# A change to a kernel

A Trainium2 kernel in raw Bass. Each change is traced through the code before it is run; then its result is given, and at the end why.

## The inputs

From the reference program:

~~~python
kernel_name = 'mk_cond_seq_d2_seqx_r8_9f6b7b'
~~~

The reference program's inputs, by name, type and shape:

~~~text
x: float32 [128, 32, 128]
cond_1024: float32 [128, 128]
L0_cond_Wqkv: float32 [128, 384]
L0_cond_bqkv: float32 [384]
L0_cond_Wproj: float32 [128, 128]
L0_cond_bproj: float32 [128]
L0_cond_W1: float32 [128, 512]
L0_cond_b1: float32 [512]
L0_cond_W2: float32 [512, 128]
L0_cond_b2: float32 [128]
L0_cond_Wt: float32 [128, 768]
L0_cond_bt: float32 [768]
L0_cond_g1: float32 [128]
L0_cond_be1: float32 [128]
L0_cond_g2: float32 [128]
L0_cond_be2: float32 [128]
L1_cond_norm1_w: float32 [128]
L1_cond_film1_w: float32 [128, 256]
L1_cond_film1_b: float32 [256]
L1_cond_q_w: float32 [128, 128]
L1_cond_q_b: float32 [128]
L1_cond_k_w: float32 [128, 128]
L1_cond_k_b: float32 [128]
L1_cond_v_w: float32 [128, 128]
L1_cond_v_b: float32 [128]
L1_cond_proj_w: float32 [128, 128]
L1_cond_proj_b: float32 [128]
L1_cond_norm2_w: float32 [128]
L1_cond_film2_w: float32 [128, 256]
L1_cond_film2_b: float32 [256]
L1_cond_mlp_w1: float32 [128, 512]
L1_cond_mlp_b1: float32 [512]
L1_cond_mlp_w2: float32 [512, 128]
L1_cond_mlp_b2: float32 [128]
~~~

## The kernel

This version passes the check below. Parts that the changes do not touch are left out, as marked.

~~~python
from contextlib import ExitStack
import concourse.bass as bass
from concourse import mybir
F32 = mybir.dt.float32
ALU = mybir.AluOpType
ACT = mybir.ActivationFunctionType
AX_X = mybir.AxisListType.X
P = 128
D = 128
NB = 128
L = 32
H, HD = 16, 8
FF = 512
NC = FF // P
TB = P // L
NT = NB * L // P
TG = 4
NG = NT // TG
GB = TG * TB
GN = TG * P
HQ = 4
VW = HD + 1
OW = H * VW
SCALE0 = HD ** -0.5
SCALE1 = D ** -0.5
OFF_BLOCK = -1.0e30
W_NAMES = [("Wt", 6 * D), ("film1", 2 * D), ("film2", 2 * D), ("Wproj", D), ("v1", D), ("proj1", D),
           ("Wqkv", 3 * D), ("W1_0", FF), ("W2_0", FF), ("q1", D), ("k1", D), ("W1_1", FF), ("W2_1", FF)]
W_AT, W_ALL = {}, 0
# ... lines 30 to 32 left out
C_NAMES = [("bt", 6), ("g1", 1), ("be1", 1), ("g2", 1), ("be2", 1), ("bq", 1), ("bk", 1), ("bv", 1), ("b1_0", NC),
           ("n1", 1), ("n2", 1), ("f1b", 2), ("f2b", 2), ("q1b", 1), ("k1b", 1), ("v1b", 1), ("b1_1", NC)]
C_AT, C_ALL = {}, 0
# ... lines 36 to 38 left out
R_NAMES = ["gate0", "gate1", "bproj0", "b2_0", "bproj1", "b2_1"]
def build(nc, x, cond, weights, columns, rows, out):
    with ExitStack() as ctx:
        def sb(name, shape):
            return ctx.enter_context(nc.sbuf_tensor(name, shape, F32))
        def sem(name):
            return ctx.enter_context(nc.semaphore(name))
        gates_d = nc.dram_tensor("gates_scratch", [NB, 2 * D], F32, kind="Internal").ap()
        values_d = nc.dram_tensor("values_scratch", [2, GN, OW], F32, kind="Internal").ap()
        X = sb("X", [P, NT, D])
        gate = sb("gate", [P, NT, 2 * D])
        W = sb("W", [P, W_ALL])
# ... lines 51 to 54 left out
        A, B = sb("A", [D, 4 * NB]), sb("B", [D, 4 * NB])
        t_mul, one_plus = sb("t_mul", [D, NB]), sb("one_plus", [D, 8])
        gate_b = sb("gate_b", [NB, 2 * D])
        vT, wvp, bcol = sb("vT", [D, D]), sb("wvp", [D, D]), sb("bcol", [D, 2, D])
        q_bias, k_bias, r_sums, r_mask = sb("q_bias", [D, 1]), sb("k_bias", [D, HQ]), sb("r_sums", [D, H]), sb("r_mask", [D, HQ])
        ident, mask, minus_half = (
            sb("ident", [P, P]), sb("mask", [P, P]), sb("minus_half", [P, TG]))
        kind = sb("kind", [P, 3, 4 * NG])
        stats, mv = sb("stats", [P, TG, 6]), sb("mv", [P, TG, 2])
        v_sb, mk, rstd, shift = (sb(n, [P, 2, TG]) for n in ("v_sb", "mk", "rstd", "shift"))
# ... lines 65 to 67 left out
        Qs = sb("Qs", [P, 2, GN])
        Vs = sb("Vs", [P, 2, TG * OW])
        Qx = sb("Qx", [P, 2, GB, HQ, L])
        Kx = sb("Kx", [P, 2, HQ, GN])
# ... lines 72 to 74 left out
        Ss, St = sb("Ss", [P, 2, GN]), sb("St", [P, 2, GN])
        PT = sb("PT", [P, TG, GN])
        rden, On, OTs = sb("rden", [P, 2, 2 * H]), sb("On", [P, 2, GN]), sb("OTs", [P, 2, GN])
        xg, yG, gb = sb("xg", [P, 2, GN]), sb("yG", [P, GN]), sb("gb", [P, GN])
        max1, nmax1 = sb("max1", [P, TG]), sb("nmax1", [P, 2, TG])
        den1, rden1 = sb("den1", [P, 2, TG]), sb("rden1", [P, TG])
        gT = Qx[:, :, :, :, :].rearrange("p v (n b) a t -> p v n (b a t)", n=NC)
        bank = [ctx.enter_context(nc.psum_tensor(f"bank{i}", [P, 512], F32)) for i in range(8)]
        hT_ps, y_ps = bank[0], bank[1]
        x_in = [sem(f"x_in{i}") for i in range(5)]
        cond_in, col_in, row_in, wt_in, wrest_in, wmlp_in = (sem(n) for n in ("cond_in", "col_in", "row_in", "wt_in", "wrest_in", "wmlp_in"))
# ... lines 86 to 92 left out
        stats_done, mv_done, v_ready, rstd_ready = sem("stats_done"), sem("mv_done"), sem("v_ready"), sem("rstd_ready")
        pool_chain, dve_chain = sem("pool_chain"), sem("dve_chain")
        xhat_ready, hT_ready, hA_ready, h_ready = (
            sem(n) for n in ("xhat_ready", "hT_ready", "hA_ready", "h_ready"))
        gb_ready, xg_ready, y_ready, y_used, x_updated = (
            sem(n) for n in ("gb_ready", "xg_ready", "y_ready", "y_used", "x_updated"))
# ... lines 99 to 105 left out
            sem(n) for n in ("s_ready", "smax_ready", "st_ready", "pt_ready", "pv_done"))
        s_used = [sem(f"s_used{i}") for i in range(2)]
        rden_ready, o_used, ot_ready, ot_moved = (sem(n) for n in ("rden_ready", "o_used", "ot_ready", "ot_moved"))
        qkv1_ready, qkv1_moved, s1_ready, s1_masked, max1_ready, sm1_ready, p1_ready, p1T_ready, p1T_moved, rden1_ready = (
            sem(n) for n in ("qkv1_ready", "qkv1_moved", "s1_ready", "s1_masked", "max1_ready", "sm1_ready", "p1_ready", "p1T_ready",
                             "p1T_moved", "rden1_ready"))
        u_ready, g_ready = sem("u_ready"), sem("g_ready")
        out_done = sem("out_done")
        def w(name, i=0, n=D):
            at = W_AT[name][0] + i * n
            return W[:, at:at + n]
        def c(name, i=0):
            at = C_AT[name][0] + i
            return col[:, at:at + 1]
        def r(name):
            return row[:, R_NAMES.index(name), :]
        def by_tile(ap):
            return ap.rearrange("p (t d) -> p t d", t=TG)
        def by_seq(ap):
            return ap.rearrange("p (b t) -> p b t", t=L)
        def wait(eng, s, n):
            if not isinstance(n, int) or n > 0:
                eng.wait_ge(s, n)
        def group_steps(eng, step, first=1, turns=3):
            for g in range(first):
                step(g, g % 2)
            with eng.Fori(0, turns) as i:
                step(i * 2 + first, first % 2)
                step(i * 2 + first + 1, (first + 1) % 2)
            for g in range(first + 2 * turns, NG):
                step(g, g % 2)
        def known(g, low, high):
            return not isinstance(g, int) or low <= g < high
        def x_group(gg):
            if isinstance(gg, int):
                g = gg % NG
                return slice(g * TG, (g + 1) * TG)
            return bass.ds(((gg) % NG) * TG, TG)
        def x_tile(gg, t):
            if isinstance(gg, int):
                return slice((gg % NG) * TG + t, (gg % NG) * TG + t + 1)
            return bass.ds((gg % NG) * TG + t, 1)
        def seqs(gg):
            if isinstance(gg, int):
                return slice(gg * GB, (gg + 1) * GB)
            return bass.ds(gg * GB, GB)
        def one(gg):
            return slice(gg, gg + 1) if isinstance(gg, int) else bass.ds(gg, 1)
        block = ctx.enter_context(nc.Block())
        @block.sync
        def _(sp):
# ... lines 157 to 207 left out
            for half in range(2):
                sp.wait_ge(x_updated, 4 * NG + 1 + half)
                tiles = slice(NT - TG + 2 * half, NT - TG + 2 * half + 2)
                sp.dma_start(ov[:, tiles, :], X[:, tiles, :]).then_inc(out_done, 16)
            sp.wait_ge(out_done, 16 * (NG + 1))
        @block.gpsimd
        def _(pool):
            pool.memset(ident[:, :], 0.0)
            pool.memset(minus_half[:, :], -0.5).then_inc(pool_chain, 1)
            pool.wait_ge(pool_chain, 1)
            pool.affine_select(out=ident[:, :], in_=ident[:, :], compare_op=ALU.not_equal, fill=1.0, base=0,
                               pattern=[[-1, P]], channel_multiplier=1).then_inc(consts_ready, 1)
            def power(gg, p):
                pool.wait_ge(v_ready, gg + 1)
                wait(pool, xhat_ready, gg - 1)
                pool.tensor_tensor(rstd[:, p, :], v_sb[:, p, :], minus_half[:, :], ALU.pow).then_inc(pool_chain, 1)
                pool.wait_ge(pool_chain, gg + 2)
                pool.tensor_tensor(shift[:, p, :], mk[:, p, :], rstd[:, p, :], ALU.mult).then_inc(rstd_ready, 1)
            def add_shift(gg, p, phase=0, g=-1):
                pool.wait_ge(hA_ready, gg + 1)
                if phase == 0:
                    wait(pool, qkv_ready, 3 * (g + 1))
                elif phase == 2:
                    pool.wait_ge(qkv1_ready, 3 * (g + 1))
                else:
                    pool.wait_ge(u_ready, NC * ((phase // 2) * NG + g + 1))
                pool.tensor_tensor(by_seq(h[:, p, :]), by_seq(hA[:, p, :]),
                                   B[:, seqs(gg)].unsqueeze(2).broadcast_to([P, GB, L]), ALU.add).then_inc(h_ready, 1)
# ... lines 236 to 241 left out
            def keep(phase, g, p):
                gg = phase * NG + g
                bias = r(["bproj0", "b2_0", "bproj1", "b2_1"][phase]).unsqueeze(1).broadcast_to([P, TG, D])
                wait(pool, x_updated, gg)
                if phase < 2:
                    wait(pool, xg_ready, gg)
                    pool.tensor_tensor(by_tile(gb[:, :]), gate[:, x_group(g), D * phase:D * (phase + 1)], bias,
                                       ALU.mult).then_inc(gb_ready, 1)
                    pool.wait_ge(gb_ready, gg + 1)
                    pool.tensor_tensor(by_tile(xg[:, p, :]), by_tile(gb[:, :]), X[:, x_group(g), :],
                                       ALU.add).then_inc(xg_ready, 1)
                else:
                    pool.tensor_tensor(by_tile(xg[:, p, :]), X[:, x_group(g), :], bias, ALU.add).then_inc(xg_ready, 1)
            def add_gated(phase, g, p):
                gg = phase * NG + g
                pool.wait_ge(y_used, gg + 2)
                at = x_group(g) if isinstance(g, int) else bass.ds((gg + NG) % NG * TG, TG)
                pool.tensor_tensor(X[:, at, :], by_tile(yG[:, :]), by_tile(xg[:, p, :]), ALU.add).then_inc(x_updated, 1)
# ... lines 260 to 270 left out
            def attention0(g, p):
# ... lines 272 to 283 left out
                if first:
# ... lines 285 to 288 left out
                    keep(0, g, p)
            def scale_rows(gg, p):
                pool.wait_ge(rstd_ready, gg + 1)
                if isinstance(gg, int) and gg == 2 * NG + 3:
                    pool.wait_ge(hT_ready, gg)
                else:
                    pool.wait_ge(hT_ready, gg - 1)
                at = x_group(gg % NG) if isinstance(gg, int) else bass.ds(gg % NG * TG, TG)
                pool.tensor_tensor(by_tile(xhat[:, p, :]), X[:, at, :],
                                   rstd[:, p, :].unsqueeze(2).broadcast_to([P, TG, D]), ALU.mult).then_inc(xhat_ready, 1)
            def attention1(g, p):
                power(2 * NG + g + 3, 1 - p)
                scale_rows(2 * NG + g + 3, 1 - p)
                if isinstance(g, int) and g == 0:
                    add_gated(1, 7, 1)
                keep(2, g, p)
                add_shift(2 * NG + g + 2, p, 2, g)
            def mlp(phase):
                def step(g, p):
                    gg = phase * NG + g
                    first = isinstance(g, int) and g == 0
                    if phase == 1 and first:
                        power(gg + 3, 1 - p)
                        pool.wait_ge(gates_in[2], 16 * TB)
                        keep(1, 0, 0)
                        add_gated(0, 7, 1)
                        add_shift(gg + 2, p, phase, g)
                        return
                    if phase == 1 or known(g, 0, 6):
                        add_shift(gg + 2, p, phase, g)
                    if phase == 1 or known(g, 0, 5):
                        power(gg + 3, 1 - p)
                    if phase == 1:
                        add_gated(1, g - 1, 1 - p)
                    keep(phase, g, p)
                return step
# ... lines 325 to 329 left out
        def _(dve):
            links = [0]
            def link(ins):
                links[0] += 1
                ins.then_inc(dve_pre, 1)
                dve.wait_ge(dve_pre, links[0])
# ... lines 336 to 338 left out
            dve.memset(kind[:, 1, 2 * NG:], 0.0)
            dve.memset(kind[:, 2, 0:2 * NG], 1e-5)
            dve.memset(kind[:, 2, 2 * NG:], 1e-6)
            dve.memset(Vs[:, :, :], 1.0)
            link(dve.memset(mask[:, :], OFF_BLOCK))
            for b in range(TB):
                last = dve.memset(mask[L * b:L * (b + 1), L * b:L * (b + 1)], 0.0)
            link(last)
            dve.wait_ge(consts_ready, 1)
            link(dve.tensor_reduce(r_sums[:, :], ident[:, :].rearrange("p (n d) -> p n d", d=HD), AX_X, ALU.add))
            link(dve.tensor_reduce(r_mask[:, :], r_sums[:, :].rearrange("p (a r) -> p r a", a=HQ), AX_X, ALU.add))
            def row_stats(gg, tiles=range(TG)):
                for t in tiles:
                    last = dve.bn_stats(stats[:, t, :], X[:, x_tile(gg, t), :])
                if tiles[-1] == TG - 1:
                    last.then_inc(stats_done, 1)
            def aggregate(gg, p, layer0=False):
                for t in range(TG):
                    last = dve.bn_aggr(mv[:, t, :], stats[:, t, :])
                last.then_inc(mv_done, 1)
                dve.wait_ge(mv_done, gg + 1)
                wait(dve, rstd_ready, gg - 1)
                if layer0:
                    dve.tensor_scalar(mk[:, p, :], mv[:, :, 0], -1.0, None, ALU.mult).then_inc(dve_chain, 1)
                    dve.tensor_scalar(v_sb[:, p, :], mv[:, :, 1], 1e-5, None, ALU.add).then_inc(v_ready, 1)
                    return
                dve.scalar_tensor_tensor(out=sqm[:, :], in0=mv[:, :, 0], scalar=kind[:, 0, one(gg)], in1=mv[:, :, 0],
                                         op0=ALU.mult, op1=ALU.mult).then_inc(dve_chain, 1)
                dve.tensor_scalar(mk[:, p, :], mv[:, :, 0], kind[:, 1, one(gg)], None, ALU.mult)
                dve.wait_ge(dve_chain, gg + 1)
                dve.scalar_tensor_tensor(out=v_sb[:, p, :], in0=sqm[:, :], scalar=kind[:, 2, one(gg)], in1=mv[:, :, 1],
                                         op0=ALU.add, op1=ALU.add).then_inc(v_ready, 1)
            def modulate(gg, p, stats_of=None):
                if stats_of is not None:
                    dve.wait_ge(stats_done, stats_of + 1)
                dve.wait_ge(hT_ready, gg + 1)
                wait(dve, h_ready, gg - 1)
                dve.tensor_tensor(by_seq(hA[:, p, :]), by_seq(hT_ps[:, :]),
                                  A[:, seqs(gg)].unsqueeze(2).broadcast_to([P, GB, L]), ALU.mult).then_inc(hA_ready, 1)
            def update(phase, g, p):
                gg = phase * NG + g
                if phase == 2:
                    dve.wait_ge(p1_ready, g + 1)
                    dve.reciprocal(rden1[:, :], den1[:, p, :]).then_inc(rden1_ready, 1)
                    dve.wait_ge(rden1_ready, g + 1)
                dve.wait_ge(y_ready, gg + 1)
                if phase < 2:
                    dve.wait_ge(x_updated, gg + 1)
                    dve.tensor_tensor(by_tile(yG[:, :]), by_tile(y_ps[:, :]), gate[:, x_group(g), D * phase:D * (phase + 1)],
                                      ALU.mult).then_inc(y_used, 1)
                elif phase == 2:
                    dve.wait_ge(xg_ready, gg + 1)
                    for t in range(TG):
                        last = dve.scalar_tensor_tensor(
                            out=X[:, x_tile(g, t), :], in0=y_ps[:, P * t:P * (t + 1)], scalar=rden1[:, t:t + 1],
                            in1=xg[:, p, P * t:P * (t + 1)], op0=ALU.mult, op1=ALU.add)
                    last.then_inc(x_updated, 1)
                else:
                    dve.wait_ge(xg_ready, gg + 1)
                    dve.tensor_tensor(X[:, x_group(g), :], by_tile(y_ps[:, :]), by_tile(xg[:, p, :]),
                                      ALU.add).then_inc(x_updated, 1)
            def row_max(g, t):
                if t % 2 == 0:
                    dve.wait_ge(s_ready, 4 * g + t + 1)
                    S = bank[4]
                else:
                    dve.wait_ge(s_copied, 2 * g + t // 2 + 1)
                    S = Sc
# ... lines 407 to 416 left out
            def o_bank(half):
                return bank[6 + half][:, 0:2 * OW].rearrange("p (n w) -> p n w", w=VW)
            def invert_sums(g, half):
                dve.wait_ge(pv_done, 4 * g + 2 * half + 2)
                dve.reciprocal(rden[:, half, :].unsqueeze(2), o_bank(half)[:, :, HD:VW]).then_inc(rden_ready, 1)
            def normalise(g, p, half):
                dve.wait_ge(rden_ready, 2 * g + half + 1)
                dve.tensor_tensor(On[:, p, 2 * P * half:2 * P * (half + 1)].rearrange("p (n d) -> p n d", d=HD),
                                  o_bank(half)[:, :, 0:HD], rden[:, half, :].unsqueeze(2).broadcast_to([P, 2 * H, HD]),
                                  ALU.mult).then_inc(o_used, 1)
            def softmax1(g, p, stats_of=None):
                dve.wait_ge(s1_ready, g + 1)
                dve.tensor_tensor(by_tile(Ss[:, p, :]), by_tile(bank[7][:, :]),
                                  mask[:, :].unsqueeze(1).broadcast_to([P, TG, P]), ALU.add).then_inc(s1_masked, 1)
                if stats_of is not None:
                    row_stats(stats_of, (0, 1))
                dve.wait_ge(s1_masked, g + 1)
                dve.tensor_reduce(max1[:, :], by_tile(Ss[:, p, :]), AX_X, ALU.max).then_inc(max1_ready, 1)
                if stats_of is not None:
                    row_stats(stats_of, (2, 3))
                    dve.wait_ge(stats_done, stats_of + 1)
                dve.wait_ge(max1_ready, g + 1)
                dve.tensor_scalar(nmax1[:, p, :], max1[:, :], -SCALE1, None, ALU.mult).then_inc(sm1_ready, 1)
            def first_stats(gg):
                dve.wait_ge(x_in[gg], 16)
                row_stats(gg)
                dve.wait_ge(stats_done, gg + 1)
                aggregate(gg, gg % 2, True)
            dve.wait_ge(condT_ready, 1)
# ... lines 446 to 507 left out
            def attention0(g, p):
# ... lines 509 to 529 left out
                if not first:
                    if p == 0:
                        dve.wait_ge(gates_in[1], 16 * TB)
                    update(0, g - 1, 1 - p)
                if known(g, 0, NG - 1):
                    turn(g + 1, 0)
                    row_max(g + 1, 1)
                if first:
                    dve.wait_ge(gates_in[0], 16 * TB)
            def mlp(phase):
                def step(g, p):
                    gg = phase * NG + g
                    if isinstance(g, int) and g == 0:
                        if phase == 1:
                            invert_sums(7, 1)
                            normalise(7, 1, 1)
                        else:
                            softmax1(7, 1)
                            update(2, 6, 0)
                    first = isinstance(g, int) and g == 0
                    if phase < 3 or known(g, 0, 5):
                        row_stats(gg + 3)
                    if first and phase == 1:
                        dve.wait_ge(stats_done, gg + 4)
                        aggregate(gg + 3, 1)
                        update(0, 7, 1)
                        dve.wait_ge(gates_in[2], 16 * TB)
                        modulate(gg + 2, p)
                    elif phase < 3 or known(g, 0, 5):
                        modulate(gg + 2, p, gg + 3)
                        aggregate(gg + 3, 1 - p)
                    elif g < 6:
                        modulate(gg + 2, p)
                    if first and phase == 3:
                        update(2, 7, 1)
                    elif not first:
                        update(phase, g - 1, 1 - p)
                return step
            def attention1(g, p):
                if known(g, 1, NG):
                    softmax1(g - 1, 1 - p, 2 * NG + g + 3)
                else:
                    row_stats(2 * NG + g + 3)
                    dve.wait_ge(stats_done, 2 * NG + g + 4)
                aggregate(2 * NG + g + 3, 1 - p)
                if isinstance(g, int) and g == 0:
                    update(1, 7, 1)
                if known(g, 2, NG):
                    update(2, g - 2, p)
                modulate(2 * NG + g + 2, p)
            group_steps(dve, attention0)
            group_steps(dve, mlp(1))
            group_steps(dve, attention1, first=2)
            group_steps(dve, mlp(3), turns=2)
            dve.wait_ge(xg_ready, 4 * NG)
            for half in range(2):
                dve.wait_ge(y_ready, 4 * NG + half)
                lo, hi = 2 * half, 2 * half + 2
                dve.tensor_tensor(X[:, NT - TG + lo:NT - TG + hi, :], by_tile(bank[6 + half][:, :])[:, lo:hi, :],
                                  by_tile(xg[:, 1, :])[:, lo:hi, :], ALU.add).then_inc(x_updated, 1)
        @block.scalar
        def _(act):
# ... lines 592 to 599 left out
            def apply(gg, p):
                act.wait_ge(rstd_ready, gg + 1)
                if isinstance(gg, int) and gg == 3 * NG + 3:
                    act.wait_ge(hT_ready, gg)
                else:
                    wait(act, hT_ready, gg - 1)
                for t in range(TG):
                    last = act.activation(xhat[:, p, P * t:P * (t + 1)], X[:, x_tile(gg, t), :], ACT.Identity,
                                          bias=shift[:, p, t:t + 1], scale=rstd[:, p, t:t + 1])
                last.then_inc(xhat_ready, 1)
# ... lines 610 to 635 left out
            def move_o(g, p):
                act.wait_ge(ot_ready, g + 1)
                act.activation(OTs[:, p, :], bank[1][:, :], ACT.Copy).then_inc(ot_moved, 1)
            def gelus(m, p, chunks=range(NC)):
                for n in chunks:
                    act.wait_ge(u_ready, NC * m + n + 1)
                    bias = c("b1_0" if m_layer[0] == 0 else "b1_1", n)
                    act.activation(gT[:, p, n, :], bank[2 + n][:, :], ACT.Gelu, bias=bias).then_inc(g_ready, 1)
# ... lines 644 to 687 left out
            def mlp(phase):
                def step(g, p):
                    m_layer[0] = phase // 2
                    m = (phase // 2) * NG + g
                    first = isinstance(g, int) and g == 0
                    if first and phase == 3:
                        exps1(7, 1)
                        move_p1(7, 1)
                    gelus(m, p, (0, 1))
                    if first and phase == 1:
                        move_o(7, 1)
                    gelus(m, p, (2, 3))
                    if first and phase == 1:
                        apply(NG + 2, 0)
                    if phase < 3 or not isinstance(g, int) or g < 5:
                        apply(phase * NG + g + 3, 1 - p)
                return step
            def exps1(g, p):
                act.wait_ge(sm1_ready, g + 1)
                act.wait_ge(x_updated, 2 * NG + g)
                for t in range(TG):
                    last = act.activation(St[:, p, P * t:P * (t + 1)], Ss[:, p, P * t:P * (t + 1)], ACT.Exp,
                                          scale=SCALE1, bias=nmax1[:, p, t:t + 1], accum_out=den1[:, p, t:t + 1])
                last.then_inc(p1_ready, 1)
            def move_p1(g, p):
                act.wait_ge(p1T_ready, g + 1)
                act.activation(PT[:, p, :], bank[6][:, :], ACT.Copy).then_inc(p1T_moved, 1)
            def move_qkv1(g, p, which):
                if which == 2 and known(g, 2, NG):
                    act.wait_ge(y_ready, 2 * NG + g - 1)
                act.wait_ge(qkv1_ready, 3 * g + which + 1)
                if which == 0:
                    act.activation(Qs[:, p, :], bank[2][:, :], ACT.Identity, bias=c("q1b")).then_inc(qkv1_moved, 1)
                elif which == 1:
                    act.activation(Kx[:, p, 0, :], bank[3][:, :], ACT.Identity, bias=c("k1b")).then_inc(qkv1_moved, 1)
                else:
                    act.activation(Vs[:, p, 0:GN], bank[4][:, :], ACT.Copy).then_inc(qkv1_moved, 1)
            def attention1(g, p):
                first = isinstance(g, int) and g == 0
                move_qkv1(g, p, 0)
                move_qkv1(g, p, 1)
                if not first:
                    exps1(g - 1, 1 - p)
                move_qkv1(g, p, 2)
                if not first:
                    move_p1(g - 1, 1 - p)
            group_steps(act, mlp(1))
            group_steps(act, attention1, first=2)
            group_steps(act, mlp(3), turns=2)
        @block.tensor
        def _(pe):
            pe.wait_ge(consts_ready, 1)
            pe.wait_ge(cond_in, 16)
            pe.transpose(bank[1][:, 0:NB], c_tok[:, :], ident[:, :]).then_inc(condT_ready, 1)
            def rows_T(gg, p):
                pe.wait_ge(xhat_ready, gg + 1)
                wait(pe, hA_ready, gg)
                for t in range(TG):
                    last = pe.transpose(hT_ps[:, P * t:P * (t + 1)], xhat[:, p, P * t:P * (t + 1)], ident[:, :])
                last.then_inc(hT_ready, 1)
# ... lines 748 to 761 left out
            def up(phase, g, p, chunks=range(NC)):
                m = (phase // 2) * NG + g
                pe.wait_ge(h_ready, phase * NG + g + 1)
                for n in chunks:
                    wait(pe, g_ready, NC * (m - 1) + n + 1)
                    last = pe.matmul(bank[2 + n][:, :], w(f"W1_{phase // 2}", n), h[:, p, :], start=True, stop=True)
                    last.then_inc(u_ready, 1)
# ... lines 769 to 876 left out
            def down(phase, g, p, y=(y_ps, y_ps)):
                gg, m = phase * NG + g, (phase // 2) * NG + g
                pe.wait_ge(g_ready, NC * (m + 1))
                if phase == 1:
                    pe.wait_ge(y_used, gg + 1)
                elif y[0] is y_ps:
                    pe.wait_ge(x_updated, gg + 1)
                for t in range(TG):
                    if y[0] is not y_ps and t == TG // 2:
                        last.then_inc(y_ready, 1)
                    for n in range(NC):
                        last = pe.matmul(y[t // 2][:, P * t:P * (t + 1)], gT[:, p, n, P * t:P * (t + 1)],
                                         w(f"W2_{phase // 2}", n), start=(n == 0), stop=(n == NC - 1))
                last.then_inc(y_ready, 1)
            def qkv1(g, p):
                pe.wait_ge(h_ready, 2 * NG + g + 1)
                wait(pe, qkv1_moved, 3 * g)
                pe.matmul(bank[2][:, :], w("q1"), h[:, p, :], start=True, stop=True).then_inc(qkv1_ready, 1)
                pe.matmul(bank[3][:, :], w("k1"), h[:, p, :], start=True, stop=True).then_inc(qkv1_ready, 1)
                for t in range(TG):
                    last = pe.matmul(bank[4][:, P * t:P * (t + 1)], h[:, p, P * t:P * (t + 1)], wvp[:, :],
                                     start=True, stop=True)
                last.then_inc(qkv1_ready, 1)
            def scores1(g, p):
                pe.wait_ge(qkv1_moved, 3 * g + 2)
                wait(pe, s1_masked, g)
                for t in range(TG):
                    at = slice(P * t, P * (t + 1))
                    last = pe.matmul(bank[7][:, at], Qs[:, p, at], Kx[:, p, 0, at], start=True, stop=True)
                last.then_inc(s1_ready, 1)
            def probs_T(g, p):
                pe.wait_ge(p1_ready, g + 1)
                for t in range(TG):
                    last = pe.transpose(bank[6][:, P * t:P * (t + 1)], St[:, p, P * t:P * (t + 1)], ident[:, :])
                last.then_inc(p1T_ready, 1)
            def values1(g, p):
                pe.wait_ge(p1T_moved, g + 1)
                pe.wait_ge(x_updated, 2 * NG + g + 1)
                for t in range(TG):
                    at = slice(P * t, P * (t + 1))
                    last = pe.matmul(y_ps[:, at], PT[:, p, at], Vs[:, p, at], start=True, stop=True)
                last.then_inc(y_ready, 1)
            def mlp(phase):
                def step(g, p):
                    gg = phase * NG + g
                    first = isinstance(g, int) and g == 0
                    if first and phase == 1:
                        output_T(7, 1)
                    elif first:
                        up(phase, g, p, (0, 1))
                        values1(6, 0)
                        up(phase, g, p, (2,))
                        probs_T(7, 1)
                        up(phase, g, p, (3,))
                    elif not (phase == 1 and isinstance(g, int) and g == 1):
                        up(phase, g, p)
                    if first and phase == 1:
                        up(1, 1, 1, (0, 1))
                        project0(7, 1)
                        up(1, 1, 1, (2, 3))
                    if phase < 3 or not isinstance(g, int) or g < 6:
                        rows_T(gg + 2, p)
                    if not first:
                        down(phase, g - 1, 1 - p)
                    elif phase == 3:
                        values1(7, 1)
                return step
            def attention1(g, p):
                first = isinstance(g, int) and g == 0
                if first:
                    pe.wait_ge(g_ready, NC * NG)
                qkv1(g, p)
                if known(g, 2, NG):
                    values1(g - 2, p)
                if first:
                    down(1, 7, 1)
                rows_T(2 * NG + g + 2, p)
                scores1(g, p)
                if known(g, 1, NG):
                    probs_T(g - 1, 1 - p)
            group_steps(pe, mlp(1), first=2)
            group_steps(pe, attention1, first=2)
            group_steps(pe, mlp(3), turns=2)
            down(3, 7, 1, (bank[6], bank[7]))
def kernel(x, cond_1024, L0_cond_Wqkv, L0_cond_bqkv, L0_cond_Wproj, L0_cond_bproj, L0_cond_W1, L0_cond_b1,
# ... lines 962 to 968 left out
    def by_a(m):
        return m.reshape(m.shape[:-1] + (HQ, HQ, HD)).swapaxes(-3, -2).reshape(m.shape)
# ... lines 971 to 993 left out
    aps = [nc.dram_tensor(n, a.shape, mybir.dt.from_np(a.dtype), kind="ExternalInput").ap() for n, a in arrays.items()]
    out = nc.dram_tensor("out", (NB * L, D), F32, kind="ExternalOutput").ap()
# ... lines 996 to 999 left out
~~~

## The check

Each version is built for the chip and then run in the instruction-level simulator with its race detector on. The run must end, and the outputs must be finite and agree with the reference within bounds. A version can fail by a data race, a semaphore race, a deadlock, NaN or inf, wrong values, a read of memory that it has not written, or a refusal by the build. The simulator fills memory that was never written with NaN and refuses most reads of bytes that still belong to an earlier tile.

## Change 1, to the kernel above

~~~diff
--- before.py
+++ after.py
@@ -23,7 +23,6 @@
 OW = H * VW
 SCALE0 = HD ** -0.5
 SCALE1 = D ** -0.5
-OFF_BLOCK = -1.0e30
 W_NAMES = [("Wt", 6 * D), ("film1", 2 * D), ("film2", 2 * D), ("Wproj", D), ("v1", D), ("proj1", D),
            ("Wqkv", 3 * D), ("W1_0", FF), ("W2_0", FF), ("q1", D), ("k1", D), ("W1_1", FF), ("W2_1", FF)]
 W_AT, W_ALL = {}, 0
@@ -57,8 +56,7 @@
         gate_b = sb("gate_b", [NB, 2 * D])
         vT, wvp, bcol = sb("vT", [D, D]), sb("wvp", [D, D]), sb("bcol", [D, 2, D])
         q_bias, k_bias, r_sums, r_mask = sb("q_bias", [D, 1]), sb("k_bias", [D, HQ]), sb("r_sums", [D, H]), sb("r_mask", [D, HQ])
-        ident, mask, minus_half = (
-            sb("ident", [P, P]), sb("mask", [P, P]), sb("minus_half", [P, TG]))
+        ident, minus_half = sb("ident", [P, P]), sb("minus_half", [P, TG])
         kind = sb("kind", [P, 3, 4 * NG])
         stats, mv = sb("stats", [P, TG, 6]), sb("mv", [P, TG, 2])
         v_sb, mk, rstd, shift = (sb(n, [P, 2, TG]) for n in ("v_sb", "mk", "rstd", "shift"))
@@ -76,8 +74,8 @@
         PT = sb("PT", [P, TG, GN])
         rden, On, OTs = sb("rden", [P, 2, 2 * H]), sb("On", [P, 2, GN]), sb("OTs", [P, 2, GN])
         xg, yG, gb = sb("xg", [P, 2, GN]), sb("yG", [P, GN]), sb("gb", [P, GN])
-        max1, nmax1 = sb("max1", [P, TG]), sb("nmax1", [P, 2, TG])
-        den1, rden1 = sb("den1", [P, 2, TG]), sb("rden1", [P, TG])
+        max1, den1, rden1 = sb("max1", [P, TG]), sb("den1", [P, TG]), sb("rden1", [P, TG])
+        ssq, squares = sb("ssq", [P, 2, TG]), sb("squares", [P, TG, D])
         gT = Qx[:, :, :, :, :].rearrange("p v (n b) a t -> p v n (b a t)", n=NC)
         bank = [ctx.enter_context(nc.psum_tensor(f"bank{i}", [P, 512], F32)) for i in range(8)]
         hT_ps, y_ps = bank[0], bank[1]
@@ -106,9 +104,9 @@
             sem(n) for n in ("s_ready", "smax_ready", "st_ready", "pt_ready", "pv_done"))
         s_used = [sem(f"s_used{i}") for i in range(2)]
         rden_ready, o_used, ot_ready, ot_moved = (sem(n) for n in ("rden_ready", "o_used", "ot_ready", "ot_moved"))
-        qkv1_ready, qkv1_moved, s1_ready, s1_masked, max1_ready, sm1_ready, p1_ready, p1T_ready, p1T_moved, rden1_ready = (
-            sem(n) for n in ("qkv1_ready", "qkv1_moved", "s1_ready", "s1_masked", "max1_ready", "sm1_ready", "p1_ready", "p1T_ready",
-                             "p1T_moved", "rden1_ready"))
+        qkv1_ready, qk1_moved, v1_moved, s1_ready, max1_ready, s1_used, p1_ready, den1_ready, rden1_ready, p1_scaled, pt1_ready, ssq_ready = (
+            sem(n) for n in ("qkv1_ready", "qk1_moved", "v1_moved", "s1_ready", "max1_ready", "s1_used", "p1_ready", "den1_ready",
+                             "rden1_ready", "p1_scaled", "pt1_ready", "ssq_ready"))
         u_ready, g_ready = sem("u_ready"), sem("g_ready")
         out_done = sem("out_done")
         def w(name, i=0, n=D):
@@ -123,6 +121,8 @@
             return ap.rearrange("p (t d) -> p t d", t=TG)
         def by_seq(ap):
             return ap.rearrange("p (b t) -> p b t", t=L)
+        def over_keys(ap):
+            return ap.unsqueeze(2).broadcast_to([P, TG, L])
         def wait(eng, s, n):
             if not isinstance(n, int) or n > 0:
                 eng.wait_ge(s, n)
@@ -217,11 +217,11 @@
             pool.wait_ge(pool_chain, 1)
             pool.affine_select(out=ident[:, :], in_=ident[:, :], compare_op=ALU.not_equal, fill=1.0, base=0,
                                pattern=[[-1, P]], channel_multiplier=1).then_inc(consts_ready, 1)
-            def power(gg, p):
+            def power(gg, p, skipped=0):
                 pool.wait_ge(v_ready, gg + 1)
                 wait(pool, xhat_ready, gg - 1)
                 pool.tensor_tensor(rstd[:, p, :], v_sb[:, p, :], minus_half[:, :], ALU.pow).then_inc(pool_chain, 1)
-                pool.wait_ge(pool_chain, gg + 2)
+                pool.wait_ge(pool_chain, gg + 2 - skipped)
                 pool.tensor_tensor(shift[:, p, :], mk[:, p, :], rstd[:, p, :], ALU.mult).then_inc(rstd_ready, 1)
             def add_shift(gg, p, phase=0, g=-1):
                 pool.wait_ge(hA_ready, gg + 1)
@@ -296,13 +296,17 @@
                 at = x_group(gg % NG) if isinstance(gg, int) else bass.ds(gg % NG * TG, TG)
                 pool.tensor_tensor(by_tile(xhat[:, p, :]), X[:, at, :],
                                    rstd[:, p, :].unsqueeze(2).broadcast_to([P, TG, D]), ALU.mult).then_inc(xhat_ready, 1)
+            def power1(gg, p):
+                pool.wait_ge(v_ready, gg + 1)
+                wait(pool, xhat_ready, gg - 1)
+                pool.tensor_tensor(rstd[:, p, :], v_sb[:, p, :], minus_half[:, :], ALU.pow).then_inc(rstd_ready, 1)
             def attention1(g, p):
-                power(2 * NG + g + 3, 1 - p)
-                scale_rows(2 * NG + g + 3, 1 - p)
                 if isinstance(g, int) and g == 0:
                     add_gated(1, 7, 1)
+                power1(2 * NG + g + 3, 1 - p)
+                scale_rows(2 * NG + g + 3, 1 - p)
+                add_shift(2 * NG + g + 2, p, 2, g)
                 keep(2, g, p)
-                add_shift(2 * NG + g + 2, p, 2, g)
             def mlp(phase):
                 def step(g, p):
                     gg = phase * NG + g
@@ -316,8 +320,10 @@
                         return
                     if phase == 1 or known(g, 0, 6):
                         add_shift(gg + 2, p, phase, g)
-                    if phase == 1 or known(g, 0, 5):
+                    if phase == 1:
                         power(gg + 3, 1 - p)
+                    elif known(g, 0, 5):
+                        power(gg + 3, 1 - p, NG)
                     if phase == 1:
                         add_gated(1, g - 1, 1 - p)
                     keep(phase, g, p)
@@ -339,11 +345,7 @@
             dve.memset(kind[:, 1, 2 * NG:], 0.0)
             dve.memset(kind[:, 2, 0:2 * NG], 1e-5)
             dve.memset(kind[:, 2, 2 * NG:], 1e-6)
-            dve.memset(Vs[:, :, :], 1.0)
-            link(dve.memset(mask[:, :], OFF_BLOCK))
-            for b in range(TB):
-                last = dve.memset(mask[L * b:L * (b + 1), L * b:L * (b + 1)], 0.0)
-            link(last)
+            link(dve.memset(Vs[:, :, :], 1.0))
             dve.wait_ge(consts_ready, 1)
             link(dve.tensor_reduce(r_sums[:, :], ident[:, :].rearrange("p (n d) -> p n d", d=HD), AX_X, ALU.add))
             link(dve.tensor_reduce(r_mask[:, :], r_sums[:, :].rearrange("p (a r) -> p r a", a=HQ), AX_X, ALU.add))
@@ -352,11 +354,11 @@
                     last = dve.bn_stats(stats[:, t, :], X[:, x_tile(gg, t), :])
                 if tiles[-1] == TG - 1:
                     last.then_inc(stats_done, 1)
-            def aggregate(gg, p, layer0=False):
+            def aggregate(gg, p, layer0=False, skipped=0):
                 for t in range(TG):
                     last = dve.bn_aggr(mv[:, t, :], stats[:, t, :])
                 last.then_inc(mv_done, 1)
-                dve.wait_ge(mv_done, gg + 1)
+                dve.wait_ge(mv_done, gg + 1 - skipped)
                 wait(dve, rstd_ready, gg - 1)
                 if layer0:
                     dve.tensor_scalar(mk[:, p, :], mv[:, :, 0], -1.0, None, ALU.mult).then_inc(dve_chain, 1)
@@ -365,7 +367,7 @@
                 dve.scalar_tensor_tensor(out=sqm[:, :], in0=mv[:, :, 0], scalar=kind[:, 0, one(gg)], in1=mv[:, :, 0],
                                          op0=ALU.mult, op1=ALU.mult).then_inc(dve_chain, 1)
                 dve.tensor_scalar(mk[:, p, :], mv[:, :, 0], kind[:, 1, one(gg)], None, ALU.mult)
-                dve.wait_ge(dve_chain, gg + 1)
+                dve.wait_ge(dve_chain, gg + 1 - skipped)
                 dve.scalar_tensor_tensor(out=v_sb[:, p, :], in0=sqm[:, :], scalar=kind[:, 2, one(gg)], in1=mv[:, :, 1],
                                          op0=ALU.add, op1=ALU.add).then_inc(v_ready, 1)
             def modulate(gg, p, stats_of=None):
@@ -377,22 +379,11 @@
                                   A[:, seqs(gg)].unsqueeze(2).broadcast_to([P, GB, L]), ALU.mult).then_inc(hA_ready, 1)
             def update(phase, g, p):
                 gg = phase * NG + g
-                if phase == 2:
-                    dve.wait_ge(p1_ready, g + 1)
-                    dve.reciprocal(rden1[:, :], den1[:, p, :]).then_inc(rden1_ready, 1)
-                    dve.wait_ge(rden1_ready, g + 1)
                 dve.wait_ge(y_ready, gg + 1)
                 if phase < 2:
                     dve.wait_ge(x_updated, gg + 1)
                     dve.tensor_tensor(by_tile(yG[:, :]), by_tile(y_ps[:, :]), gate[:, x_group(g), D * phase:D * (phase + 1)],
                                       ALU.mult).then_inc(y_used, 1)
-                elif phase == 2:
-                    dve.wait_ge(xg_ready, gg + 1)
-                    for t in range(TG):
-                        last = dve.scalar_tensor_tensor(
-                            out=X[:, x_tile(g, t), :], in0=y_ps[:, P * t:P * (t + 1)], scalar=rden1[:, t:t + 1],
-                            in1=xg[:, p, P * t:P * (t + 1)], op0=ALU.mult, op1=ALU.add)
-                    last.then_inc(x_updated, 1)
                 else:
                     dve.wait_ge(xg_ready, gg + 1)
                     dve.tensor_tensor(X[:, x_group(g), :], by_tile(y_ps[:, :]), by_tile(xg[:, p, :]),
@@ -424,19 +415,33 @@
                 dve.tensor_tensor(On[:, p, 2 * P * half:2 * P * (half + 1)].rearrange("p (n d) -> p n d", d=HD),
                                   o_bank(half)[:, :, 0:HD], rden[:, half, :].unsqueeze(2).broadcast_to([P, 2 * H, HD]),
                                   ALU.mult).then_inc(o_used, 1)
-            def softmax1(g, p, stats_of=None):
+            def softmax1(g, p):
                 dve.wait_ge(s1_ready, g + 1)
-                dve.tensor_tensor(by_tile(Ss[:, p, :]), by_tile(bank[7][:, :]),
-                                  mask[:, :].unsqueeze(1).broadcast_to([P, TG, P]), ALU.add).then_inc(s1_masked, 1)
-                if stats_of is not None:
-                    row_stats(stats_of, (0, 1))
-                dve.wait_ge(s1_masked, g + 1)
-                dve.tensor_reduce(max1[:, :], by_tile(Ss[:, p, :]), AX_X, ALU.max).then_inc(max1_ready, 1)
-                if stats_of is not None:
-                    row_stats(stats_of, (2, 3))
-                    dve.wait_ge(stats_done, stats_of + 1)
+                dve.tensor_reduce(max1[:, :], by_seq(bank[7][:, 0:P]), AX_X, ALU.max).then_inc(max1_ready, 1)
                 dve.wait_ge(max1_ready, g + 1)
-                dve.tensor_scalar(nmax1[:, p, :], max1[:, :], -SCALE1, None, ALU.mult).then_inc(sm1_ready, 1)
+                dve.tensor_tensor(by_seq(Ss[:, p, 0:P]), by_seq(bank[7][:, 0:P]), over_keys(max1[:, :]),
+                                  ALU.subtract).then_inc(s1_used, 1)
+            def normalise1(g, p):
+                dve.wait_ge(p1_ready, g + 1)
+                dve.tensor_reduce(den1[:, :], by_seq(St[:, p, 0:P]), AX_X, ALU.add).then_inc(den1_ready, 1)
+                dve.wait_ge(den1_ready, g + 1)
+                dve.reciprocal(rden1[:, :], den1[:, :]).then_inc(rden1_ready, 1)
+                dve.wait_ge(rden1_ready, g + 1)
+                dve.tensor_tensor(by_seq(St[:, p, P:2 * P]), by_seq(St[:, p, 0:P]), over_keys(rden1[:, :]),
+                                  ALU.mult).then_inc(p1_scaled, 1)
+                dve.wait_ge(p1_scaled, g + 1)
+                if known(g, 2, NG):
+                    dve.wait_ge(y_ready, 2 * NG + g - 1)
+                dve.transpose(PT[:, p, 0:P], St[:, p, P:2 * P]).then_inc(pt1_ready, 1)
+            def move_v1(g, p):
+                dve.wait_ge(qkv1_ready, 3 * g + 3)
+                if known(g, 2, NG):
+                    dve.wait_ge(y_ready, 2 * NG + g - 1)
+                dve.tensor_copy(Vs[:, p, 0:GN], bank[4][:, :]).then_inc(v1_moved, 1)
+            def mean_square(gg, p):
+                dve.wait_ge(ssq_ready, gg - 2 * NG - 2)
+                wait(dve, rstd_ready, gg - 1)
+                dve.tensor_scalar(v_sb[:, p, :], ssq[:, p, :], 1.0 / D, 1e-6, ALU.mult, ALU.add).then_inc(v_ready, 1)
             def first_stats(gg):
                 dve.wait_ge(x_in[gg], 16)
                 row_stats(gg)
@@ -539,12 +544,14 @@
             def mlp(phase):
                 def step(g, p):
                     gg = phase * NG + g
+                    skipped = 0 if phase == 1 else NG
                     if isinstance(g, int) and g == 0:
                         if phase == 1:
                             invert_sums(7, 1)
                             normalise(7, 1, 1)
                         else:
                             softmax1(7, 1)
+                            normalise1(7, 1)
                             update(2, 6, 0)
                     first = isinstance(g, int) and g == 0
                     if phase < 3 or known(g, 0, 5):
@@ -556,8 +563,8 @@
                         dve.wait_ge(gates_in[2], 16 * TB)
                         modulate(gg + 2, p)
                     elif phase < 3 or known(g, 0, 5):
-                        modulate(gg + 2, p, gg + 3)
-                        aggregate(gg + 3, 1 - p)
+                        modulate(gg + 2, p, gg + 3 - skipped)
+                        aggregate(gg + 3, 1 - p, False, skipped)
                     elif g < 6:
                         modulate(gg + 2, p)
                     if first and phase == 3:
@@ -566,17 +573,19 @@
                         update(phase, g - 1, 1 - p)
                 return step
             def attention1(g, p):
-                if known(g, 1, NG):
-                    softmax1(g - 1, 1 - p, 2 * NG + g + 3)
-                else:
-                    row_stats(2 * NG + g + 3)
-                    dve.wait_ge(stats_done, 2 * NG + g + 4)
-                aggregate(2 * NG + g + 3, 1 - p)
-                if isinstance(g, int) and g == 0:
+                first = isinstance(g, int) and g == 0
+                if not first:
+                    softmax1(g - 1, 1 - p)
+                    normalise1(g - 1, 1 - p)
+                move_v1(g, p)
+                if first:
+                    mean_square(2 * NG + g + 3, 1 - p)
                     update(1, 7, 1)
+                modulate(2 * NG + g + 2, p)
+                if not first:
+                    mean_square(2 * NG + g + 3, 1 - p)
                 if known(g, 2, NG):
                     update(2, g - 2, p)
-                modulate(2 * NG + g + 2, p)
             group_steps(dve, attention0)
             group_steps(dve, mlp(1))
             group_steps(dve, attention1, first=2)
@@ -692,7 +701,6 @@
                     first = isinstance(g, int) and g == 0
                     if first and phase == 3:
                         exps1(7, 1)
-                        move_p1(7, 1)
                     gelus(m, p, (0, 1))
                     if first and phase == 1:
                         move_o(7, 1)
@@ -703,34 +711,32 @@
                         apply(phase * NG + g + 3, 1 - p)
                 return step
             def exps1(g, p):
-                act.wait_ge(sm1_ready, g + 1)
-                act.wait_ge(x_updated, 2 * NG + g)
-                for t in range(TG):
-                    last = act.activation(St[:, p, P * t:P * (t + 1)], Ss[:, p, P * t:P * (t + 1)], ACT.Exp,
-                                          scale=SCALE1, bias=nmax1[:, p, t:t + 1], accum_out=den1[:, p, t:t + 1])
-                last.then_inc(p1_ready, 1)
-            def move_p1(g, p):
-                act.wait_ge(p1T_ready, g + 1)
-                act.activation(PT[:, p, :], bank[6][:, :], ACT.Copy).then_inc(p1T_moved, 1)
-            def move_qkv1(g, p, which):
-                if which == 2 and known(g, 2, NG):
-                    act.wait_ge(y_ready, 2 * NG + g - 1)
+                act.wait_ge(s1_used, g + 1)
+                if known(g, 2, NG):
+                    act.wait_ge(pt1_ready, g - 1)
+                act.activation(St[:, p, 0:P], Ss[:, p, 0:P], ACT.Exp, scale=SCALE1).then_inc(p1_ready, 1)
+            def sum_squares(gg, p, tiles):
+                if tiles[0] == 0:
+                    act.wait_ge(x_updated, gg - NG + 2)
+                    act.wait_ge(v_ready, gg - 1)
+                for t in tiles:
+                    last = act.activation(squares[:, t, :], X[:, x_tile(gg, t), :], ACT.Square, accum_out=ssq[:, p, t:t + 1])
+                if tiles[-1] == TG - 1:
+                    last.then_inc(ssq_ready, 1)
+            def move_qk1(g, p, which):
                 act.wait_ge(qkv1_ready, 3 * g + which + 1)
                 if which == 0:
-                    act.activation(Qs[:, p, :], bank[2][:, :], ACT.Identity, bias=c("q1b")).then_inc(qkv1_moved, 1)
-                elif which == 1:
-                    act.activation(Kx[:, p, 0, :], bank[3][:, :], ACT.Identity, bias=c("k1b")).then_inc(qkv1_moved, 1)
+                    act.activation(Qs[:, p, :], bank[2][:, :], ACT.Identity, bias=c("q1b")).then_inc(qk1_moved, 1)
                 else:
-                    act.activation(Vs[:, p, 0:GN], bank[4][:, :], ACT.Copy).then_inc(qkv1_moved, 1)
+                    act.activation(Kx[:, p, 0, :], bank[3][:, :], ACT.Identity, bias=c("k1b")).then_inc(qk1_moved, 1)
             def attention1(g, p):
                 first = isinstance(g, int) and g == 0
-                move_qkv1(g, p, 0)
-                move_qkv1(g, p, 1)
                 if not first:
                     exps1(g - 1, 1 - p)
-                move_qkv1(g, p, 2)
-                if not first:
-                    move_p1(g - 1, 1 - p)
+                sum_squares(2 * NG + g + 3, 1 - p, (0, 1))
+                move_qk1(g, p, 0)
+                move_qk1(g, p, 1)
+                sum_squares(2 * NG + g + 3, 1 - p, (2, 3))
             group_steps(act, mlp(1))
             group_steps(act, attention1, first=2)
             group_steps(act, mlp(3), turns=2)
@@ -890,31 +896,33 @@
                 last.then_inc(y_ready, 1)
             def qkv1(g, p):
                 pe.wait_ge(h_ready, 2 * NG + g + 1)
-                wait(pe, qkv1_moved, 3 * g)
+                wait(pe, qk1_moved, 2 * g)
                 pe.matmul(bank[2][:, :], w("q1"), h[:, p, :], start=True, stop=True).then_inc(qkv1_ready, 1)
                 pe.matmul(bank[3][:, :], w("k1"), h[:, p, :], start=True, stop=True).then_inc(qkv1_ready, 1)
+                wait(pe, v1_moved, g)
                 for t in range(TG):
                     last = pe.matmul(bank[4][:, P * t:P * (t + 1)], h[:, p, P * t:P * (t + 1)], wvp[:, :],
                                      start=True, stop=True)
                 last.then_inc(qkv1_ready, 1)
             def scores1(g, p):
-                pe.wait_ge(qkv1_moved, 3 * g + 2)
-                wait(pe, s1_masked, g)
+                pe.wait_ge(qk1_moved, 2 * g + 2)
+                wait(pe, s1_used, g)
                 for t in range(TG):
-                    at = slice(P * t, P * (t + 1))
-                    last = pe.matmul(bank[7][:, at], Qs[:, p, at], Kx[:, p, 0, at], start=True, stop=True)
+                    for b in range(TB):
+                        at = slice(P * t + L * b, P * t + L * (b + 1))
+                        last = pe.matmul(bank[7][L * b:L * (b + 1), L * t:L * (t + 1)], Qs[:, p, at], Kx[:, p, 0, at],
+                                         start=True, stop=True)
                 last.then_inc(s1_ready, 1)
-            def probs_T(g, p):
-                pe.wait_ge(p1_ready, g + 1)
+            def values1(g, p):
+                pe.wait_ge(pt1_ready, g + 1)
+                pe.wait_ge(v1_moved, g + 1)
+                pe.wait_ge(x_updated, 2 * NG + g + 1)
+                pe.wait_ge(wmlp_in, 16)
                 for t in range(TG):
-                    last = pe.transpose(bank[6][:, P * t:P * (t + 1)], St[:, p, P * t:P * (t + 1)], ident[:, :])
-                last.then_inc(p1T_ready, 1)
-            def values1(g, p):
-                pe.wait_ge(p1T_moved, g + 1)
-                pe.wait_ge(x_updated, 2 * NG + g + 1)
-                for t in range(TG):
-                    at = slice(P * t, P * (t + 1))
-                    last = pe.matmul(y_ps[:, at], PT[:, p, at], Vs[:, p, at], start=True, stop=True)
+                    for b in range(TB):
+                        rows_of = slice(L * b, L * (b + 1))
+                        last = pe.matmul(y_ps[rows_of, P * t:P * (t + 1)], PT[rows_of, p, L * t:L * (t + 1)],
+                                         Vs[rows_of, p, P * t:P * (t + 1)], start=True, stop=True)
                 last.then_inc(y_ready, 1)
             def mlp(phase):
                 def step(g, p):
@@ -925,9 +933,7 @@
                     elif first:
                         up(phase, g, p, (0, 1))
                         values1(6, 0)
-                        up(phase, g, p, (2,))
-                        probs_T(7, 1)
-                        up(phase, g, p, (3,))
+                        up(phase, g, p, (2, 3))
                     elif not (phase == 1 and isinstance(g, int) and g == 1):
                         up(phase, g, p)
                     if first and phase == 1:
@@ -946,14 +952,12 @@
                 if first:
                     pe.wait_ge(g_ready, NC * NG)
                 qkv1(g, p)
-                if known(g, 2, NG):
-                    values1(g - 2, p)
                 if first:
                     down(1, 7, 1)
                 rows_T(2 * NG + g + 2, p)
+                if known(g, 2, NG):
+                    values1(g - 2, p)
                 scores1(g, p)
-                if known(g, 1, NG):
-                    probs_T(g - 1, 1 - p)
             group_steps(pe, mlp(1), first=2)
             group_steps(pe, attention1, first=2)
             group_steps(pe, mlp(3), turns=2)
~~~

### Trace

1. Hunks in order.
 - `OFF_BLOCK`, `mask` and its memsets go; `ident` and `minus_half` stay.
 - `nmax1` goes; `den1` shrinks to [P,TG]; `ssq` [P,2,TG] and `squares` [P,TG,D] are new.
 - Semaphores: `qkv1_moved` splits into `qk1_moved` and `v1_moved`; `s1_masked`, `sm1_ready`, `p1T_*` go; `s1_used`, `den1_ready`, `p1_scaled`, `pt1_ready`, `ssq_ready` arrive.
 - Pool: `power` takes `skipped`; `power1` is new; `attention1` is reordered.
 - Vector: `aggregate` takes `skipped`; `softmax1` is packed; `normalise1`, `move_v1`, `mean_square` are new; `update(2)` takes the plain add.
 - Scalar: `exps1` is packed; `sum_squares` is new; `move_v` for layer 1 leaves.
 - PE: `scores1` and `values1` use 32x32 tiles; `probs_T` goes.

2. Space. `mask` gives back 512 bytes per partition and `squares` takes 2048; the total cannot be formed, since several allocations are left out. Semaphores go from ten to twelve here.

3. Skipped counts. Phase 2 formerly made eight aggregates (gg 19..26); now `mean_square` makes them and increments only `v_ready`. At phase 3, g=0, gg+3=27. `stats_done`, `mv_done` and `dve_chain` stand at 19 after gg 0..18; the next makes 20 = 27+1-8. `modulate(gg+2,p,gg+3-skipped)` waits `stats_of+1` = 20. Right. `pool_chain` is 1+19=20 after gg 18; `power(27,p,8)` waits 27+2-8=21. Right. `rstd_ready` and `v_ready` still count every gg.

4. Is the layer-1 norm for gg 19..26 equal to mean square? `kind[:,1,2*NG:]` is zero, and epsilon is 1e-6, so mk is 0 and the variance plus mean squared is used; line 337 for `kind[:,0]` is left out but fits 1. `ssq/D + 1e-6` matches. `scale_rows` uses only `rstd`, so `shift` need not be written. In phase 3 `apply` uses shift, written by `power`. The group of gg=26, 2*NG+7+3, which is group 2 of phase 3, is applied by `scale_rows`.

5. `sum_squares` waits. For gg=19 (g=0) it reads X group 3 and waits `x_updated` ≥ gg-8+2=13. After phase 0, `x_updated` is 8; phase-1 group 3 makes 12, so 13 means group 4. That is stricter, but is it met? `add_gated(1,4)` comes at mlp(1) g=5, before. At g=4 (gg=23, X group 7): wait 17, so phase-1 group 7 gives 16 and phase-2 group 0 gives 17. Old `row_stats` read X from Vector itself. At g=5, gg=24: X group 0 of phase 3, needs 17, wait 18; at g=7: gg=26, group 2, needs 19, wait 20. `update(2,g-2)` makes x_updated 18+(g-2): at g=5, group 3 gives 21.

6. Does the wait deadlock? At g=4 `sum_squares(23)` precedes `move_qk1(4)` and wants 17, group 0 of phase 2, made in Vector step g=2. At g=3 (gg=22) wait 16, made by Pool's `add_gated(1,7)` at g=0. At g=5 wait 18, Vector step 3. At g=0, 13 is past. At g=7, 20 is Vector step 5. No cycle there. The `v_ready` wait is gg-1: for gg=19, 18, meaning v 0..17; for gg=21 it is 20, meaning v for gg=19 read `ssq` slot 0's parity, made earlier. Right for the two-slot `ssq`.

7. `ssq_ready` in `mean_square`: gg=19 waits 1; gg=26 waits 8. Correct. `squares[:,t,:]` is rewritten by Scalar each group, unread; same engine, in FIFO order. Is a same-engine write after write flagged? The old per-group `St` rewrites had waits two groups apart. Here `act.wait_ge(v_ready, gg-1)` means `mean_square(gg-2)` ran after `ssq_ready` for gg-2; the write of gg-1's `squares` is not covered by this. The Trainium skill states that ScalarE's queue is strict FIFO, and a single engine's writes go through one pipeline. A passing parallel exists: `sqm` is written by Vector each aggregate, but there `dve_chain` and mv waits order it; `stats` has `row_stats` following `aggregate` with `mv_done` waits. The case `max1` is ordered through `max1_ready`. For gg-1's first half, Scalar's waits on `qkv1_ready` before the rewrite do not depend on it. The write-after-write on `squares` leaves either value unread; whether it is a race stays a risk.

8. Vector order in a step g≥1: `softmax1(g-1)`, `normalise1(g-1)`, `move_v1(g)`, `modulate(g+2)`, `mean_square`, `update(2,g-2)`. Scalar: `exps1(g-1)`, squares of tiles 0 and 1, `move_qk1(g)`, squares of tiles 2 and 3. PE: `qkv1(g)`, `rows_T(g+2)`, `values1(g-2)`, `scores1(g)`. Pool: `power1(g+3)`, `scale_rows(g+3)`, `add_shift(g+2)`, `keep(g)`.
 - `rows_T(2NG+g+2)` needs `xhat_ready` gg+1, made by Pool in step g-1 (g=0: by Scalar `apply(18)` at mlp(1) g=7).
 - `scale_rows(g+3)` waits `hT_ready` gg-1, i.e. rows_T for index gg-2; gg=27 special case is for phase 3 only there.
 - `modulate(g+2)` needs `hT_ready` 2NG+g+3, from PE step g, after `qkv1(g)`, which needs `v1_moved` ≥ g, Vector step g-1, and `h_ready` 2NG+g+1 from Pool step g-2. Closed.
 - `mean_square(gg)` after `modulate`; `power1(gg)` waits for it before `add_shift(g+2)`, which needs hA and `qkv1_ready` of step g. Fine.
 - `update(2,g-2)` needs `y_ready` 2NG+g-1 from PE `values1(g-2)` after rows_T, and `xg_ready` from `keep(2,g-2)`. Fine.
 - `values1(g-2)` waits `x_updated` 2NG+g-1, `update(2,g-3)`; Vector step g-1. For g=2 it wants 17-1=16... exactly 2*8+0+1=17 for argument 0.

9. That last number needs resolving. `values1(0)` waits `x_updated` ≥ 17. Phase-3 `down` for y_ps waits `x_updated` gg+1 too, and the final stores wait `4*NG+1+half`, so the total before the last two halves is 32 for 31 full updates; one extra increment exists early. So `x_updated` starts at 1 and `values1(0)` wants all 16 prior groups. Then in step 5, `sum_squares` at gg needs index: phase-1 group 3 done gives 1+8+4=13 = gg-6. Exact. For gg=26: phase-2 group 2 gives 1+16+3=20. Exact, from Vector step 4. The cycle check: gg=23 needs 17, phase-1 group 7, at Pool g=0; only easier.

10. Does Pool's `add_gated(1,7)` now first in step 0 deadlock? It needs `y_used` 17 from Vector `update(1,7)`, which follows `mean_square(19)` and `move_v1(0)`. `mean_square(19)` needs `ssq_ready` 1 and `rstd_ready` 18, made earlier. `ssq_ready` comes after Scalar's `move_qk1(0)`, needing `qkv1(0)`: `h_ready` 17, made by Pool `add_shift(gg+2)` in mlp(1) g=6. `update(1,7)` needs `y_ready` 16 from `down(1,7)`, right after `qkv1(0)`. All before `rows_T(18)`. `x_updated` ≥ 13 needs `add_gated(1,3)`. Closed.

11. WAR on `h`: `add_shift(2,g)` waits `qkv1_ready` 3(g+1), unchanged. `keep(2,g)` waits `x_updated` gg, i.e. index offset 1: gg=16+g means update(2,g-2) done, which read `xg[p]`. Vector step g makes it, before Pool's need; `update(2,g-2)` needs no later Pool work.

12. `keep` reads X group g while Scalar squares or Pool scale read other groups; `update(2,g-2)` writes group g-2, whose `squares` read was in phase 2 step g-2-3 or earlier, and `scale_rows` likewise. At phase-3 indices group 0 (gg=24) is read after its update. `update(3,g)` writes groups 0..2 after `keep(3)` on Pool, past `scale_rows`; the squares feed `rstd_ready`.

13. Packed layout. `scores1` output rows 32b, columns 32t, of `bank[7][:,0:128]`: stationary `Qs` [128,32], moving `Kx` [128,32], K=128, column tiles b. The Trainium skill's PSUM page says `first_mm` clears bits on the bank times the written quadrant, but each group is one matmul, so nothing accumulates. Different column tiles in one bank are allowed on one row tile.

14. `values1`: lhsT `PT[32b.., 32t..]`, K=32 at row tile b, output at quadrant b: tile (32b,32b). Row tiles differ, and all write bank 1. The Trainium skill's PSUM page says two TensorE writes from different row tiles of one tiling mode into one bank and quadrant raise a collision; the column tile here equals b, so the quadrants differ. Its quoted guide says different row tiles must not access the same bank at once, but the measured collision is for one bank × quadrant. Within one quadrant, the row tile is constantly b. The following writer of y_ps, `down(3,0)` or `up`, uses all rows: bank 1 is rewritten only after `x_updated` shows it read.

15. Transpose: Vector 32x32 blockwise. `St` row (b,q), column (t,k) becomes PT row (b,k), column (t,q). `values1` lhsT = PT[k,q], out[q,:]. Correct. `by_seq` of 128 columns gives [p, 4, 32]; `over_keys` gives [P,4,32]. Max and sum are per row and tile. Scaling by `SCALE1` within Exp after subtraction equals the former value.

16. Hazards in `Ss`, `St`, `PT`. `softmax1(g)` writes `Ss[p]`, last read by `exps1(g-2)`; `normalise1(g-2)` waited `p1_ready`. `exps1(g)` writes `St[p,0:P]`, read by the scaling of g-2; wait `pt1_ready` g-1 covers it. `PT[p]` was read by `values1(g-2)`: wait `y_ready` 2NG+g-1 is met in Vector's order? `normalise1(g)` runs in step g+1, `values1(g-2)` in PE step g. Met. `max1` rewritten after `s1_used` of g-1: Vector's `p1_ready` wait implies it. `rden1` reads end before `p1_scaled`. `den1` likewise. `bank[7]` rewrite waits `s1_used` g. First use against the layer-0 `bank[7]` readers: those precede via `add_gated` and mlp chains, and the first `bank[7]` write stands where it did.

17. `Vs[p]` by Vector: wait `y_ready` 2NG+g-1 for `values1(g-2)`, but Vector step g asks this in `move_v1(g)`, and PE runs `values1(g-2)` in step g after `qkv1(g)` and `rows_T(g+2)`. `rows_T(g+2)` waits `xhat_ready` (Pool step g-1) and `hA_ready` gg = modulate(g+1), Vector step g-1. `values1(g-2)` waits `pt1_ready` g-1 (Vector step g-1), `v1_moved` g-1, `x_updated` 2NG+g-1 (Vector step g-1, `update(g-3)`). All earlier. `qkv1(g)`'s `v1_moved` ≥ g is step g-1. Closed.

18. Phase 3, g=0: Vector `softmax1(7)`, `normalise1(7)` (wait `y_ready` 22, `values1(5)`, done), `update(2,6)`. PE `up(…,(0,1))` waits `g_ready` only; bank 2/3 readers `move_qk1(7)`: `scores1(7)` waited `qk1_moved` 16. Banks 4: `up` chunk 2 overwrites bank 4, read by `move_v1(7)` on Vector. `values1(6)` before it waits only `v1_moved` ≥ 7, not 8; but `pt1_ready` ≥ 7 is `normalise1(6)`, in Vector step 7 before `move_v1(7)`. Is anything else ordering it? `h_ready` 25 is `add_shift` index 24 from modulate(24) in Vector step 6. `x_updated` ≥ 23 is `update(2,5)`, Vector step 7, after `move_v1(7)`. Its completion follows `move_v1(7)` in Vector queue order, with `rows_T`/modulate waits between: modulate(25) waits `hT_ready`, not `v1_moved`. Vector is strict FIFO and drains per op, so completion is in order.

19. gT aliases Qx, not `Kx`, so `gelus` in phase 3 do not touch scores. Bank 5 and bank 6: `down(3,7)` into banks 6 and 7 waits `g_ready`; bank 7's last reader `softmax1(7)` came long before. Removing `move_p1` leaves bank 6 unread since layer 0.

20. `wmlp_in` wait added before `values1`: threshold 16 on a single load's semaphore; its issue is left out, and no printed line fixes that its count is exactly 16.

21. Forecast. No fault is established. The riskiest new accesses are bank 4 in phase 3, closed by `pe.wait_ge(x_updated, 2 * NG + g + 1)` behind `move_v1(7)`, and the 32x32 writes into `y_ps`, closed by each row tile owning its quadrant. A remaining risk is a race on the rewritten `squares`, on one engine.

Verdict before the run: it passes the check (chance of passing: 72 in 100).

### Result

The version failed with a data race.

~~~text
RaceCondition: Single-core race (core 0)
READ(xg) without proper synchronization with prior op WRITE(xg) which is Pool instruction #131, but this READ is only synchronized with Pool instructions through #130.
Prior Instruction I-585 :  PL TensorTensor wait:S[gb_ready]>=16 out=[dt.float32@xg_set+512:[[1024, 128], [1, 512]]] in=[dt.float32@gb_set:[[512, 128], [1, 512]], dt.float32@X_set+3584:[[4096, 128], [1, 512]]] op=AluOpType.add  update:S[xg_ready]++1
Current Instruction I-587 :  PL TensorTensor wait:S[y_used]>=17 out=[dt.float32@X_set+3584:[[4096, 128], [1, 512]]] in=[dt.float32@yG_set:[[512, 128], [1, 512]], dt.float32@xg_set+512:[[1024, 128], [1, 512]]] op=AluOpType.add  update:S[x_updated]++1
~~~

## Trying a fix

The message sets two Pool instructions against each other. I-585 is `keep(1, 7, 1)`, writing `xg[:, 1, :]` at offset 512 after `gb_ready` 16. I-587 is `add_gated(1, 7, 1)`, reading it after `y_used` 17 = 15 + 2. The last Pool completion known is the `gb` product, #130; the write is #131. `y_used` comes from `update(1, 7)`, which waits for no `xg_ready`. Before the change `power` and `scale_rows` stood between, and their waits on later Pool work covered the write; moving `add_gated(1, 7, 1)` to the front of `attention1` removed that cover. The call needs `xg_ready` 16, one per `keep` of two phases. Waiting there keeps the new order. Another same-engine rewrite is `squares`, which `sum_squares(gg)` writes without a wait of its own on the previous group's `ssq_ready`, gg - 2 * NG - 3.

~~~diff
--- before.py
+++ after.py
@@ -303,4 +303,5 @@
             def attention1(g, p):
                 if isinstance(g, int) and g == 0:
+                    pool.wait_ge(xg_ready, 2 * NG)
                     add_gated(1, 7, 1)
                 power1(2 * NG + g + 3, 1 - p)
@@ -720,4 +721,5 @@
                     act.wait_ge(x_updated, gg - NG + 2)
                     act.wait_ge(v_ready, gg - 1)
+                    wait(act, ssq_ready, gg - 2 * NG - 3)
                 for t in tiles:
                     last = act.activation(squares[:, t, :], X[:, x_tile(gg, t), :], ACT.Square, accum_out=ssq[:, p, t:t + 1])
~~~

`xg_ready` stands at 16 once `keep(1, 7, 1)` ends, and no later `keep` is issued before the wait, so it ends and covers the read. The `squares` wait asks 0 for gg 19, which is skipped, and 7 for gg 26, both already issued by Scalar in order. Neither can deadlock. The risk left is a fault hidden behind this one, in the 32-row matmuls, the `wmlp_in` count or the left-out layer-0 lines. Chance of passing: 77 in 100.

The patched version passed the check.

The run confirms that the wait on `xg_ready` removes the reported race; the patched version was not run on a chip. It cures the fault and keeps the new Pool order, holding `add_gated(1, 7, 1)` only for the write that it reads. The second wait adds no order to `squares`, which nothing reads: `exps1(g-1)` has already waited for `s1_used`, which Vector raises after `mean_square` has waited for the previous group's `ssq_ready`. The try takes up `squares` from the code alone: no run reported a race there, and none tested that hunk alone. Some of the calls of `keep(0, ...)` and the early increment of `y_used` lie in left-out lines, so the counts 16 and 17 rest partly on those; the wait values in the message and the pass agree with them.

## Why change 1 failed

The rule that decides is the message's: Pool program order alone does not order a read after an earlier Pool write. A wait on the write's own count, or on a later Pool compute instruction's, or an explicit drain has to stand between; the wait may be direct or go through another engine's instruction that had such a wait. Before the change `pool.wait_ge(pool_chain, gg + 2)` in `power` was the first such wait.

Whether a chip is harmed is unclear. Both operands start at partition 0, so each core reads what it wrote itself; the Trainium skill's page "GPSIMD Engine Reference" warns of partitions that a different core wrote.

The trace in hindsight. Step 10 went wrong. It asked only "Does Pool's `add_gated(1,7)` now first in step 0 deadlock?" and traced `y_used`. It never asked what orders the read of `xg[:, p, :]`; Pool's queue order was silently taken as enough. Step 11 looked at `xg` only for reuse by `keep(2, g)`. Listing the waits that `power` supplied before the move would have shown the gap, since its replacement `power1` comes behind the read and has no `pool_chain` wait at all.

Smaller slips: with step 9's offset of one, the 13 in step 5 means group 3 of phase 1 and is not stricter than needed, and its gg = 24 and 26 need 18 and 20, not 17 and 19. The 17 in step 6 is `add_gated(1,7)`, as step 9 then says. Step 6's 16 is `add_gated(1, 6)`, not `add_gated(1,7)`, its 18 is group 0 of phase 2, from Vector step 2, and its 20 comes from Vector step 4. Step 6 also puts gg = 19 and 21 in `ssq` slot 0; `1 - p` is 1 there, so they share slot 1. Step 8 gives `scale_rows` the special case gg = 27 and otherwise the wait `gg - 1`; its special case is `2 * NG + 3` = 19, where it waits `hT_ready` 19, and 27 is the one in `apply`. Step 14 calls `up` a writer of `y_ps`; `up` writes banks 2 to 5. Step 18 says that `up` waits for `g_ready` only, but it waits for `h_ready` too. Step 21 forecast a pass, and none of the risks it names is the reported race.

To carry over. When an instruction is moved ahead of a helper on the same Pool queue, list the waits that helper gave it and check that each operand written by an earlier Pool instruction still has a completion wait, direct or through another engine, before the read.
